# A change to a kernel

A Trainium2 kernel in raw Bass. Each change is traced through the code before it is run; then its result is given, and at the end why.

## The inputs

From the reference program:

~~~python
kernel_name = 'mk_decoder_postln_d2_seqx_r8_daa6f8'
~~~

The reference program's inputs, by name, type and shape:

~~~text
x: float32 [64, 64, 128]
ctx_1024: float32 [64, 64, 128]
mask_BxS2_bk0: bool [64, 64]
L0_attn_Wq: float32 [128, 128]
L0_attn_bq: float32 [128]
L0_attn_Wk: float32 [128, 128]
L0_attn_bk: float32 [128]
L0_attn_Wv: float32 [128, 128]
L0_attn_bv: float32 [128]
L0_attn_Wo: float32 [128, 128]
L0_attn_bo: float32 [128]
L0_attn_rel_bias: float32 [16, 257]
L0_xattn_Wq: float32 [128, 128]
L0_xattn_Wk: float32 [128, 128]
L0_xattn_Wv: float32 [128, 128]
L0_xattn_Wo: float32 [128, 128]
L0_ffn_Ws1: float32 [128, 64]
L0_ffn_Ws2: float32 [64, 128]
L0_ffn_W1: float32 [8, 128, 64]
L0_ffn_W2: float32 [8, 64, 128]
L0_ffn_Wr: float32 [128, 8]
L1_attn_proj_mat: float32 [8, 128]
L1_attn_Wq: float32 [128, 128]
L1_attn_bq: float32 [128]
L1_attn_Wk: float32 [128, 128]
L1_attn_bk: float32 [128]
L1_attn_Wv: float32 [128, 128]
L1_attn_bv: float32 [128]
L1_attn_Wo: float32 [128, 128]
L1_attn_bo: float32 [128]
L1_xattn_g1: float32 [128]
L1_xattn_b1: float32 [128]
L1_xattn_g2: float32 [128]
L1_xattn_b2: float32 [128]
L1_xattn_Wq: float32 [128, 1024]
L1_xattn_Wkv: float32 [128, 2048]
L1_xattn_Wout: float32 [1024, 128]
L1_ffn_norm1_w: float32 [128]
L1_ffn_w1: float32 [512, 128]
L1_ffn_act_scale: float32 [1]
L1_ffn_act_bias: float32 [1]
L1_ffn_norm2_w: float32 [512]
L1_ffn_w2: float32 [128, 512]
~~~

## The kernel

This version passes the check below. Parts that the changes do not touch are left out, as marked.

~~~python
from contextlib import ExitStack
import numpy as np
import concourse.bass as bass
from concourse import mybir
F32 = mybir.dt.float32
BF16 = mybir.dt.bfloat16
I32 = mybir.dt.int32
ALU = mybir.AluOpType
ACT = mybir.ActivationFunctionType
AX = mybir.AxisListType
P = 128
S = 64
B = 64
H = 16
DH = 8
NT = B * S // P
T = 4
G = NT // T
GB = 2 * T
# ... lines 20 to 31 left out
def columns(widths):
    at, where = 0, {}
# ... lines 34 to 37 left out
class Count:
    def __init__(self, i, per):
        self.i, self.per = i, per
    def __call__(self, n):
        assert 1 <= n <= self.per
        return self.i * self.per + n
class Chain:
    def __init__(self, eng, sem, i, per):
        self.eng, self.sem, self.at, self.n = eng, sem, Count(i, per), 0
    def __call__(self, ins):
        self.n += 1
        ins.then_inc(self.sem, 1)
        self.eng.wait_ge(self.sem, self.at(self.n))
class Norm:
    def __init__(self, sb):
        self.sums, self.stats, self.moments = sb("sums", [P, T, P]), sb("stats", [P, T, 6]), sb("mom", [P, T, 2])
def residual_step(nc, c, norm, step, tile, t, branch, x):
    step(nc.vector.tensor_tensor(norm.sums[:, t, :], branch, x, ALU.add))
    step(nc.vector.bn_stats(norm.stats[:, t, :], norm.sums[:, t, :]))
    nc.vector.tensor_scalar(c["stream"][:, bass.ds(tile, 1), :], norm.sums[:, t, :], 1.0, None, ALU.mult)
    return nc.vector.bn_aggr(norm.moments[:, t, :], norm.stats[:, t, :])
def keep_moments(nc, c, norm, i):
    return nc.vector.tensor_scalar(c["moments"][:, bass.ds(i * T, T), :], norm.moments[:, :, :], 1.0, None, ALU.mult)
def attention_phase(nc, ctx, c, name, cross):
    sb = lambda n, shape, dt=F32: ctx.enter_context(nc.sbuf_tensor(f"{name}_{n}", shape, dt))
# ... lines 63 to 65 left out
    stream, moments, rstd, ps = c["stream"], c["moments"], c["rstd"], c["psum"]
    pre = "c_" if cross else "a_"
    scale = float(DH) ** -0.5
    xs = sb("xs", [P, T, P])
# ... lines 70 to 74 left out
    prob = sb("prob", [P, 2, H, S])
    probT = sb("probT", [P, 2, PAIRS, P])
    top = sb("top", [P, 2, H])
# ... lines 78 to 80 left out
    norm = Norm(sb)
# ... lines 82 to 89 left out
        s["ctx_in"] = sem("ctx_in")
        s["cT_sb"] = sem("cT_sb")
        s["cT_ps"] = sem("cT_ps")
    STEPS = (4 if cross else 5) * T
    with nc.Block() as block:
# ... lines 95 to 102 left out
        def _(pe):
            pe.wait_ge(s["v_ones"], 1)
            with pe.Fori(0, G) as i:
# ... lines 106 to 108 left out
                    last = nc.tensor.transpose(ps[:, 0, t * P:(t + 1) * P], xs[:, t, :], k("ident"))
# ... lines 110 to 113 left out
                        last = nc.tensor.transpose(ps[:, 1, t * P:(t + 1) * P], cs[:, t, :], k("ident"))
# ... lines 115 to 132 left out
                def scores(t):
# ... lines 134 to 145 left out
                    pe.wait_ge(s["exped"], per_tile(t + 1))
# ... lines 147 to 166 left out
                        pe.wait_ge(s["tile_done"], per_tile(t))
                    nc.tensor.transpose(ps[:, 7, 0:P], ao[:, t % 2, :], k("ident")).then_inc(s["aoT_ps"], 1)
# ... lines 169 to 208 left out
        def _(dve):
# ... lines 210 to 214 left out
            with dve.Fori(0, G) as i:
                one, per_tile = Count(i, 1), Count(i, T)
                step = Chain(dve, s["steps"], i, STEPS)
# ... lines 218 to 243 left out
                    dve.wait_ge(s["scores"], per_tile(t + 1))
# ... lines 245 to 248 left out
                        step(nc.vector.tensor_tensor(prob[:, t % 2, :, :], sc, c["relbias"][:, :, :], ALU.add))
# ... lines 250 to 253 left out
                def divide(t):
                    dve.wait_ge(s["pv_ps"], per_tile(t + 1))
                    pv = ps[:, 6, 0:PAIRS * VW].rearrange("p (j v) -> p j v", v=VW)
                    step(nc.vector.reciprocal(inv[:, t % 2, :].rearrange("p (j e) -> p j e", e=2), pv[:, :, 2 * DH:VW]))
                    nc.vector.tensor_tensor(
                        ao[:, t % 2, :].rearrange("p (j e d) -> p j e d", e=2, d=DH),
                        pv[:, :, 0:2 * DH].rearrange("p j (e d) -> p j e d", e=2),
                        inv[:, t % 2, :].rearrange("p (j e) -> p j e", e=2).unsqueeze(3).to_broadcast([P, PAIRS, 2, DH]),
                        ALU.mult).then_inc(s["ao_ready"], 1)
# ... lines 263 to 266 left out
                    residual_step(nc, c, norm, step, i * T + t, t, ps[:, 7, P:2 * P], xs[:, t, :]).then_inc(s["tile_done"], 1)
# ... lines 268 to 276 left out
                dve.wait_ge(s["tile_done"], per_tile(T))
# ... lines 278 to 281 left out
        def _(pool):
            with pool.Fori(0, G) as i:
# ... lines 284 to 288 left out
                else:
                    pool.wait_ge(s["xT_ps"], one(1))
                    nc.gpsimd.tensor_tensor(xs[:, :, :], xs[:, :, :], w("a_bo").unsqueeze(1).to_broadcast([P, T, P]),
                                            ALU.add).then_inc(s["bo_added"], 1)
                pool.wait_ge(s["proj_sb"], one(1))
                for t in range(T):
                    if t >= 2:
                        pool.wait_ge(s["scores"], per_tile(t - 1))
# ... lines 297 to 301 left out
                pool.wait_ge(s["turn_done"], one(1))
# ... lines 303 to 305 left out
        last = nc.vector.tensor_scalar(xs[:, t, :], c["stream"][:, bass.ds(tile, 1), :], c["moments"][:, bass.ds(tile, 1), 0],
                                       c["rstd"][:, bass.ds(tile, 1)], ALU.subtract, ALU.mult)
    return last
def experts_phase(nc, ctx, c, name):
    sb = lambda n, shape, dt=F32: ctx.enter_context(nc.sbuf_tensor(f"{name}_{n}", shape, dt))
# ... lines 311 to 313 left out
    w, ps = c["w"], c["psum"]
    E, F = 8, 64
    C = E * F // P
    xs, xT, norm = sb("xs", [P, T, P]), sb("xT", [P, T * P]), Norm(sb)
    logits, best, gap = sb("logits", [P, T, E]), sb("best", [P, T, E]), sb("gap", [P, T])
    chosen, prob = sb("chosen", [P, T, E]), sb("prob", [P, T, E, F], BF16)
    relu, gated, hid = sb("relu", [P, 2, T * P]), sb("gated", [P, 2, T * P]), sb("hid", [P, C + 1, T * P])
    yT = sb("yT", [P, T * P])
    STEPS = 5 + 2 * T
    with nc.Block() as block:
        @block.tensor
        def _(pe):
            pe.wait_ge(s["pad_zero"], 1)
            with pe.Fori(0, G) as i:
                one, up, down = Count(i, 1), Count(i, C + 1), Count(i, C)
                pe.wait_ge(s["staged"], one(1))
                for t in range(T):
                    last = nc.tensor.transpose(ps[:, 0, t * P:(t + 1) * P], xs[:, t, :], c["const"]("ident"))
# ... lines 332 to 342 left out
                def pick(n):
                    if n == 0:
                        pe.wait_ge(s["prob"], one(1))
# ... lines 346 to 366 left out
                    last = nc.tensor.transpose(ps[:, 7, t * P:(t + 1) * P], yT[:, t * P:(t + 1) * P], c["const"]("ident"))
                last.then_inc(s["y_ps"], 1)
                pe.wait_ge(s["turn_done"], one(1))
        @block.scalar
        def _(act):
            with act.Fori(0, G) as i:
                one, up, down = Count(i, 1), Count(i, C + 1), Count(i, C)
                act.wait_ge(s["xT_ps"], one(1))
                nc.scalar.copy(xT[:, :], ps[:, 0, :]).then_inc(s["xT_sb"], 1)
                act.wait_ge(s["gap"], one(1))
                nc.scalar.activation(gap[:, :], gap[:, :], ACT.Exp).then_inc(s["expgap"], 1)
# ... lines 378 to 396 left out
                nc.scalar.copy(yT[:, :], ps[:, 6, :]).then_inc(s["down_sb"], 1)
                act.wait_ge(s["turn_done"], one(1))
        @block.vector
        def _(dve):
            nc.vector.memset(hid[:, C, :], 0.0).then_inc(s["pad_zero"], 1)
            with dve.Fori(0, G) as i:
                one, up, down = Count(i, 1), Count(i, C + 1), Count(i, C)
                step = Chain(dve, s["steps"], i, STEPS)
                stage_tiles(nc, c, xs, i).then_inc(s["staged"], 1)
# ... lines 406 to 416 left out
                nc.vector.tensor_tensor(prob[:, :, :, :], chosen[:, :, :].unsqueeze(3).to_broadcast([P, T, E, F]),
                                        gap[:, :].unsqueeze(2).unsqueeze(3).to_broadcast([P, T, E, F]), ALU.mult).then_inc(s["prob"], 1)
# ... lines 419 to 424 left out
                for t in range(T):
                    if t == 0:
                        dve.wait_ge(s["y_ps"], one(1))
                    residual_step(nc, c, norm, step, i * T + t, t, ps[:, 7, t * P:(t + 1) * P], xs[:, t, :]).then_inc(s["tile_done"], 1)
                dve.wait_ge(s["tile_done"], Count(i, T)(T))
                assert step.n == STEPS, step.n
                keep_moments(nc, c, norm, i).then_inc(s["turn_done"], 1)
                dve.wait_ge(s["turn_done"], one(1))
def fourier_phase(nc, ctx, c, name):
    sb = lambda n, shape, dt=F32: ctx.enter_context(nc.sbuf_tensor(f"{name}_{n}", shape, dt))
# ... lines 435 to 437 left out
    w, ps = c["w"], c["psum"]
# ... lines 439 to 442 left out
    UPG = T * KU + Q4 * 2
    MAGIC = 1.5 * 2.0 ** 23
    TWO_PI, HALF_PI = 6.2831850, 1.5707962
    xs, xT, norm = sb("xs", [P, T, P]), sb("xT", [P, T * P]), Norm(sb)
# ... lines 447 to 454 left out
    oT, yT = sb("oT", [P, Q4, T * P]), sb("yT", [P, T * P])
# ... lines 456 to 458 left out
    STEPS = UPG + 2 * T
    with nc.Block() as block:
        @block.tensor
        def _(pe):
            pe.wait_ge(s["consts"], 6)
            with pe.Fori(0, G) as i:
                one, per_tile, unit, quarter = Count(i, 1), Count(i, T), Count(i, UPG), Count(i, Q4)
                pe.wait_ge(s["staged"], one(1))
                for t in range(T):
                    last = nc.tensor.transpose(ps[:, 6, t * P:(t + 1) * P], xs[:, t, :], c["const"]("ident"))
# ... lines 469 to 514 left out
                            last = nc.tensor.transpose(ps[:, 6 + n // 4, (n % 4) * P:(n % 4 + 1) * P], kvs[:, q, e, :], c["const"]("ident"))
# ... lines 516 to 543 left out
                for par in range(2):
                    for q in range(Q4):
                        if par == 0:
                            pe.wait_ge(s["o_sb"], quarter(q + 1))
                        at = (par * Q4 + q) * P
# ... lines 549 to 551 left out
                last.then_inc(s["y_ps"], 1)
                pe.wait_ge(s["yT_sb"], one(1))
                for t in range(T):
                    last = nc.tensor.transpose(ps[:, 7, t * P:(t + 1) * P], yT[:, t * P:(t + 1) * P], c["const"]("ident"))
                last.then_inc(s["yt_ps"], 1)
                pe.wait_ge(s["turn_done"], one(1))
        @block.scalar
        def _(act):
# ... lines 560 to 563 left out
            with act.Fori(0, G) as i:
                one, per_tile, unit, quarter = Count(i, 1), Count(i, T), Count(i, UPG), Count(i, Q4)
                act.wait_ge(s["xT_ps"], one(1))
                nc.scalar.copy(xT[:, :], ps[:, 6, :]).then_inc(s["xT_sb"], 1)
                act.wait_ge(s["qkv_ps"], one(1))
                nc.scalar.activation(qT[:, :], ps[:, 4, :], ACT.Identity, bias=qb[:, :], scale=turn_scale)
                nc.scalar.activation(kT[:, :], ps[:, 5, :], ACT.Identity, bias=kb[:, :], scale=turn_scale).then_inc(s["qk_sb"], 1)
                def features(n):
# ... lines 572 to 588 left out
                    nc.scalar.activation(cos, view(wrap[:, n % 2, :]), ACT.Sin, bias=half_pi[:, :], scale=-TWO_PI).then_inc(s["feats"], 1)
                for n in range(UPG):
                    features(n)
                    v = n - T * KU
                    if n < T * KU:
                        if n % 2 == 0 and n >= 2:
# ... lines 595 to 598 left out
                            nc.scalar.copy(kvs[:, :, :, :], ps[:, 4:6, :].rearrange("p a (b e m) -> p (a b) e m", b=2, e=2)).then_inc(s["kv_sb"], 1)
                    elif v == 0:
                        act.wait_ge(s["kv_ps"], per_tile(T))
                        act.wait_ge(s["kvT_ps"], per_tile(T - 1))
                        nc.scalar.copy(kvs[:, :, :, :], ps[:, 4:6, :].rearrange("p a (b e m) -> p (a b) e m", b=2, e=2)).then_inc(s["kv_sb"], 1)
                act.wait_ge(s["y_ps"], one(1))
                nc.scalar.activation(yT[:, :].rearrange("p (t b s) -> p b t s", b=2, s=S),
                                     ps[:, 6, :].rearrange("p (b t s) -> p b t s", b=2, s=S), ACT.Identity,
                                     bias=w("f_bo")).then_inc(s["yT_sb"], 1)
                act.wait_ge(s["turn_done"], one(1))
        @block.vector
        def _(dve):
# ... lines 611 to 613 left out
            with dve.Fori(0, G) as i:
                one, per_tile, unit, quarter = Count(i, 1), Count(i, T), Count(i, UPG), Count(i, Q4)
                step = Chain(dve, s["steps"], i, STEPS)
                stage_tiles(nc, c, xs, i).then_inc(s["staged"], 1)
# ... lines 618 to 652 left out
                for t in range(T):
                    if t == 0:
                        dve.wait_ge(s["yt_ps"], one(1))
                    residual_step(nc, c, norm, step, i * T + t, t, ps[:, 7, t * P:(t + 1) * P], xs[:, t, :]).then_inc(s["tile_done"], 1)
                dve.wait_ge(s["tile_done"], per_tile(T))
                assert step.n == STEPS, step.n
                keep_moments(nc, c, norm, i).then_inc(s["turn_done"], 1)
                dve.wait_ge(s["turn_done"], one(1))
        @block.gpsimd
        def _(pool):
            nc.gpsimd.tensor_tensor(projX[:, :, :], w("f_proj").unsqueeze(1).to_broadcast([P, H, M]),
                                    c["const"]("headmask").unsqueeze(2).to_broadcast([P, H, M]), ALU.mult).then_inc(s["consts"], 1)
def latents_phase(nc, ctx, c, name):
# ... lines 666 to 674 stand in the diff
    keep, drop, bias = sb("keep", [P, NT]), sb("drop", [P, NT]), sb("bias", [P, B])
    A, N = sb("A", [P, H, P]), sb("N", [P, H, P])
    ident, ident16 = c["const"]("ident"), c["ident16"]
    ones16, ones32 = sb("ones16", [P, P], BF16), sb("ones32", [P, P])
    with ExitStack() as early:
        load = lambda n, shape, dt=F32: early.enter_context(nc.sbuf_tensor(f"{name}_{n}", shape, dt))
        mats = load("mats", [P, 4, PAIRS, P])
        cs = load("cs", [P, NT, P])
        mask = load("mask", [P, NT + B], mybir.dt.uint8)
        stats = load("stats2", [P, 4, 6])
        xn = load("xn", [P, 4, P])
        momt = load("momt", [P, 4, 2])
        with nc.Block() as block:
            @block.sync
            def _(sp):
                sp.dma_start(mats[:, :, :, :], c["l_mats"]).then_inc(s["mats_in"], 16)
                sp.dma_start(mask[:, :], c["mask"]).then_inc(s["mats_in"], 16)
                sp.dma_start(cs[:, :, :], c["ctx"]).then_inc(s["ctx_in"], 16)
            @block.tensor
            def _(pe):
                pe.wait_ge(s["mats_in"], 32)
                for h in range(H):
# ... lines 697 to 699 left out
                    r = slice(par * S, par * S + S)
                    at = (h % 8 // 2) * P
                    nc.tensor.matmul(ps[:, par, at:at + P], mats[r, 0, h // 2, :], mats[r, 1, h // 2, :], start=True, stop=True)
                    last = nc.tensor.matmul(ps[:, 2 + par, at:at + P], mats[r, 2, h // 2, :], mats[r, 3, h // 2, :], start=True, stop=True)
# ... lines 704 to 706 left out
            def _(act):
                for q in range(2):
                    act.wait_ge(s["ab_ps"], q + 1)
                    for par in range(2):
                        heads = slice(8 * q + par, 8 * q + 8, 2)
                        nc.scalar.activation(A[:, heads, :], ps[:, par, :].rearrange("p (h d) -> p h d", d=P), ACT.Copy,
                                             scale=0.125).then_inc(s["ab_sb"], 1)
                        nc.scalar.copy(N[:, heads, :], ps[:, 2 + par, :].rearrange("p (h d) -> p h d", d=P)).then_inc(s["ab_sb"], 1)
# ... lines 715 to 718 left out
            def _(dve):
                nc.vector.memset(ones16[:, :], 1.0)
                nc.vector.memset(ones32[:, :], 1.0)
                dve.wait_ge(s["mats_in"], 32)
                nc.vector.tensor_scalar(keep[:, :], mask[:, 0:NT], 1.0, None, ALU.mult)
                nc.vector.tensor_scalar(drop[:, :], mask[:, 0:NT], -1.0, 1.0, ALU.mult, ALU.add)
                nc.vector.tensor_scalar(bias[:, :], mask[:, NT:NT + B], 1e30, 1e30, ALU.mult, ALU.subtract)
                dve.wait_ge(s["ctx_in"], 16)
                with dve.Fori(0, NT // 2) as i:
                    step = Chain(dve, s["prep_steps"], i, 3)
                    for u in range(2):
                        tile = i * 2 + u
                        nc.vector.tensor_scalar(xn[:, u, :], c["stream"][:, bass.ds(tile, 1), :], c["moments"][:, bass.ds(tile, 1), 0],
                                                c["rstd"][:, bass.ds(tile, 1)], ALU.subtract, ALU.mult)
                    step(nc.vector.tensor_scalar(xn[:, 2:4, :], cs[:, bass.ds(i * 2, 2), :], 1.0, None, ALU.mult))
                    nc.vector.tensor_scalar(c["stream"][:, bass.ds(i * 2, 2), :], xn[:, 0:2, :], 1.0, None, ALU.mult)
                    for u in range(4):
                        last = nc.vector.bn_stats(stats[:, u, :], xn[:, u, :])
                    step(last)
                    dve.sem_inc(s["taken"], 1)
                    for u in range(4):
                        last = nc.vector.bn_aggr(momt[:, u, :], stats[:, u, :])
                    step(last)
                    nc.vector.tensor_scalar(mom2[:, bass.ds(i * 2, 2), :], momt[:, 0:2, :], 1.0, None, ALU.mult)
                    nc.vector.tensor_scalar(momc[:, bass.ds(i * 2, 2), :], momt[:, 2:4, :], 1.0, None, ALU.mult).then_inc(s["prep"], 1)
                dve.wait_ge(s["prep"], NT // 2)
                nc.vector.tensor_scalar(rstd2[:, :], mom2[:, :, 1], LN_EPS, None, ALU.add)
                nc.vector.tensor_scalar(rstdc[:, :], momc[:, :, 1], LN_EPS, None, ALU.add).then_inc(s["stats2"], 1)
# ... lines 747 to 764 stand in the diff
            sp.dma_start(craw[:, :, :], c["ctx"][:, 0:T, :]).then_inc(s["ctx_in"], 16)
            with sp.Fori(1, G) as i:
                sp.wait_ge(s["scaled"], i)
# ... lines 768 to 775 stand in the diff
                for t in range(T):
# ... lines 777 to 793 stand in the diff
                        last = nc.tensor.matmul(ps[:, j // 4, (j % 4) * P:(j % 4 + 1) * P], th16[:, b, 2 * j:2 * j + 2, :],
# ... lines 795 to 804 stand in the diff
                    pe.wait_ge(s["diag"], batch(b + 1))
# ... lines 806 to 929 stand in the diff
        "mags mag_ps quant ws_ready staged ss1 root1 x_ready x_ps x_sb h_ps r_sb h_sb g_sb ss2 root2 q_ready q_ps q_sb y_ps "
        "tile_done turn_done steps wsteps taken out1").split()}
    w, ps = c["w"], c["psum"]
    HID = 512
    HC = HID // P
    MAGIC = 1.5 * 2.0 ** 23
    EPS_NORM, EPS_Q = 1e-8, 1e-5
    xs, norm = sb("xs", [P, T, P]), Norm(sb)
    wq, wtmp = sb("wq", [P, 2, HID], BF16), sb("wtmp", [P, 2, HID])
    mags, wmean, wscale, ones = sb("mags", [P, 2]), sb("wmean", [P, 2]), sb("wscale", [P, 2]), sb("ones", [P, P])
    sq, ss1, ss2 = sb("sq", [P, T, HID]), sb("ss1", [P, T]), sb("ss2", [P, T])
    xn, amax, xscale, deq = sb("xn", [P, T, P]), sb("amax", [P, T]), sb("xscale", [P, T]), sb("deq", [P, T])
# ... lines 942 to 944 left out
    hi, hiT = sb("hi", [P, T, HID], BF16), sb("hiT", [P, 2, HID], BF16)
    eps = sb("eps", [P, 1])
    raw = [w("b_w1"), w("b_w2")]
    EARLY, STEPS = 4, 2 * (3 + 6) + 3 * T
    def quantise(link, values, out, scales, deqs, biggest, width, weight_mean):
        wide = lambda a: a.unsqueeze(2).to_broadcast([P, T, width])
        link(nc.vector.tensor_reduce(biggest[:, :], values, AX.X, ALU.max, apply_absolute_value=True))
        link(nc.vector.tensor_scalar(biggest[:, :], biggest[:, :], EPS_Q, None, ALU.max))
        link(nc.vector.reciprocal(scales[:, :], biggest[:, :]))
# ... lines 954 to 957 left out
        return nc.vector.tensor_scalar(out, values, MAGIC, MAGIC, ALU.add, ALU.subtract)
    with nc.Block() as block:
        def down(pe, per_tile, t):
# ... lines 961 to 964 left out
            if t == T - 1:
                last.then_inc(s["y_ps"], 1)
        @block.tensor
        def _(pe):
# ... lines 969 to 971 left out
            with pe.Fori(0, G) as i:
# ... lines 973 to 975 left out
                    last = nc.tensor.matmul(ps[:, 0, t * P:(t + 1) * P], xi[:, t, :], c["ident16"][:, :], start=True, stop=True)
# ... lines 977 to 986 left out
                        last = nc.tensor.matmul(ps[:, 5 + t % 2, n * P:(n + 1) * P], hi[:, t, n * P:(n + 1) * P], c["ident16"][:, :],
                                                start=True, stop=True)
# ... lines 989 to 992 left out
                pe.wait_ge(s["turn_done"], one(1))
        @block.scalar
        def _(act):
            with act.Fori(0, G) as i:
                one, per_tile = Count(i, 1), Count(i, T)
                act.wait_ge(s["staged"], one(1))
# ... lines 999 to 1002 left out
                nc.scalar.activation(ss1[:, :], ss1[:, :], ACT.Sqrt, bias=eps[:, :], scale=1.0 / P).then_inc(s["root1"], 1)
                act.wait_ge(s["x_ps"], one(1))
                nc.scalar.copy(xiT[:, :], ps[:, 0, :]).then_inc(s["x_sb"], 1)
# ... lines 1006 to 1017 left out
                nc.scalar.activation(ss2[:, :], ss2[:, :], ACT.Sqrt, bias=eps[:, :], scale=1.0 / HID).then_inc(s["root2"], 1)
                for t in range(T):
                    act.wait_ge(s["q_ps"], per_tile(t + 1))
                    nc.scalar.copy(hiT[:, t % 2, :], ps[:, 5 + t % 2, :]).then_inc(s["q_sb"], 1)
                act.wait_ge(s["turn_done"], one(1))
        @block.vector
        def _(dve):
            early = Chain(dve, s["wsteps"], 0, EARLY)
# ... lines 1026 to 1039 left out
            with dve.Fori(0, G) as i:
                one, per_tile = Count(i, 1), Count(i, T)
                step = Chain(dve, s["steps"], i, STEPS)
                wide = lambda a, n: a.unsqueeze(2).to_broadcast([P, T, n])
                stage_tiles(nc, c, xs, i).then_inc(s["staged"], 1)
# ... lines 1045 to 1048 left out
                quantise(step, xn[:, :, :], xi[:, :, :], xscale, deq, amax, P, wmean[:, 0:1]).then_inc(s["x_ready"], 1)
                for t in range(T):
                    dve.wait_ge(s["h_sb"], per_tile(t + 1))
                    nc.vector.tensor_scalar(hh[:, t, :], r[:, t, :], w("b_as"), w("b_ab"), ALU.mult, ALU.add).then_inc(s["g_sb"], 1)
# ... lines 1053 to 1056 left out
                quantise(step, hn[:, :, :], hi[:, :, :], hscale, deq2, amax2, HID, wmean[:, 1:2]).then_inc(s["q_ready"], 1)
                dve.wait_ge(s["y_ps"], one(1))
                for t in range(T):
                    step(nc.vector.tensor_scalar(xn[:, t, :], ps[:, 7, t * P:(t + 1) * P], deq2[:, t:t + 1], None, ALU.mult))
                    residual_step(nc, c, norm, step, i * T + t, t, xn[:, t, :], xs[:, t, :]).then_inc(s["tile_done"], 1)
                dve.wait_ge(s["tile_done"], per_tile(T))
                assert step.n == STEPS, step.n
                keep_moments(nc, c, norm, i).then_inc(s["turn_done"], 1)
                dve.wait_ge(s["turn_done"], one(1))
def norm_phase(nc, ctx, c, name):
# ... lines 1067 to 1069 left out
    with nc.Block() as block:
        @block.vector
        def _(dve):
            nc.vector.tensor_scalar(rstd[:, :], c["moments"][:, :, 1], LN_EPS, None, ALU.add).then_inc(var_ready, 1)
            dve.wait_ge(root_ready, 1)
            nc.vector.reciprocal(rstd[:, :], rstd[:, :])
# ... lines 1076 to 1079 left out
def output_phase(nc, ctx, c, out):
    normed = c["sem"]("normed")
    stored = c["sem"]("stored")
    y = ctx.enter_context(nc.sbuf_tensor("y_out", [P, NT, P], F32))
    out = out.rearrange("(n k) s d -> (k s) n d", k=2)
    with nc.Block() as block:
        @block.vector
        def _(dve):
            with dve.Fori(0, NT) as i:
                nc.vector.tensor_scalar(y[:, bass.ds(i, 1), :], c["stream"][:, bass.ds(i, 1), :], c["moments"][:, bass.ds(i, 1), 0],
                                        c["rstd"][:, bass.ds(i, 1)], ALU.subtract, ALU.mult).then_inc(normed, 1)
        @block.sync
        def _(sp):
            with sp.Fori(0, G) as i:
                sp.wait_ge(normed, i * T + T)
                sp.dma_start(out[:, bass.ds(i * T, T), :], y[:, bass.ds(i * T, T), :]).then_inc(stored, 16)
# ... lines 1096 to 1105 stand in the diff
            return taken[-1]
        def phase_end():
            nc.clear_and_free_semaphores(taken)
            nc.all_engine_barrier()
# ... lines 1110 to 1133 stand in the diff
            def _(dve):
                nc.vector.memset(c["moments"][:, :, :], 0.0)
                nc.vector.memset(c["rstd"][:, :], 1.0)
        phases = [lambda x: attention_phase(nc, x, c, "a", False), lambda x: attention_phase(nc, x, c, "c", True),
# ... lines 1138 to 1143 stand in the diff
                phase(own)
                norm_phase(nc, own, c, f"n{n}")
                phase_end()
        with ExitStack() as own:
            output_phase(nc, own, c, out)
def laid_out(inp):
    f = {k: np.asarray(v) for k, v in inp.items()}
    col = lambda v: np.reshape(v, (-1, 1))
    rows = lambda v: np.broadcast_to(np.reshape(v, (1, -1)), (P, np.size(v)))
    turned = lambda wt: wt.reshape(H, 2, DH // 2, P)[:, ::-1].reshape(P, P).T
    w = {
        "a_wq": f["L0_attn_Wq"].T, "a_wk": f["L0_attn_Wk"].T, "a_wv": f["L0_attn_Wv"].T, "a_wo": f["L0_attn_Wo"].T,
        "a_bq": col(f["L0_attn_bq"]), "a_bk": col(f["L0_attn_bk"]), "a_bv": rows(f["L0_attn_bv"]), "a_bo": rows(f["L0_attn_bo"]),
# ... lines 1157 to 1165 left out
    w["f_proj"] = np.tile(f["L1_attn_proj_mat"], (H, 1))
# ... lines 1167 to 1197 left out
def kernel(**inputs):
# ... lines 1199 to 1202 left out
    ins = {n: nc.dram_tensor(f"in_{n}", a.shape, mybir.dt.from_np(a.dtype), kind="ExternalInput").ap() for n, a in arrays.items()}
# ... lines 1204 to 1206 left out
~~~

## The check

Each version is built for the chip and then run in the instruction-level simulator with its race detector on. The run must end, and the outputs must be finite and agree with the reference within bounds. A version can fail by a data race, a semaphore race, a deadlock, NaN or inf, wrong values, a read of memory that it has not written, or a refusal by the build. The simulator fills memory that was never written with NaN and refuses most reads of bytes that still belong to an earlier tile.

## Change 1, to the kernel above

~~~diff
--- before.py
+++ after.py
@@ -666,9 +666,9 @@
     sb = lambda n, shape, dt=F32: ctx.enter_context(nc.sbuf_tensor(f"{name}_{n}", shape, dt))
     s = {n: c["sem"](f"{name}_{n}") for n in (
         "mats_in ab_ps ab_sb stats2 root2 ctx_in prep prep_steps consts staged scaled latT_ps latT_sb ctxT_ps XT_sb X_ps X_sb "
-        "th_ps th_sb th16 rough top diag scores exped px_ps px_sb recip y_ps yT_sb yt_ps steps tile_done turn_done pool_steps taken").split()}
+        "th_ps th_sb th16 rough top diag scores exped sums share px_ps px_sb recip y_ps yT_sb yt_ps steps tile_done turn_done pool_steps taken XT16").split()}
     w, ps = c["w"], c["psum"]
-    xs, norm = sb("xs", [P, T, P]), Norm(sb)
+    norm = Norm(sb)
     lat, cx = sb("lat", [P, T, P]), sb("cx", [P, T, P])
     mom2, momc = sb("mom2", [P, NT, 2]), sb("momc", [P, NT, 2])
     rstd2, rstdc = sb("rstd2", [P, NT]), sb("rstdc", [P, NT])
@@ -747,18 +747,20 @@
                 dve.wait_ge(s["root2"], 1)
                 nc.vector.reciprocal(rstd2[:, :], rstd2[:, :])
                 nc.vector.reciprocal(rstdc[:, :], rstdc[:, :])
-    bias_now = sb("bias_now", [P, GB])
+    bias_now = sb("bias_now", [P, 2, GB])
     craw = sb("craw", [P, T, P])
-    gx = sb("gx", [P, 4, T, P])
+    gx = sb("gx", [P, 2, T, P])
     XT, XT16 = sb("XT", [P, GB, 2, S]), sb("XT16", [P, GB, 2 * S], BF16)
     X = sb("X", [P, GB, P])
     th, th16 = sb("th", [P, GB, H, S]), sb("th16", [P, GB, H, S], BF16)
     top, diag = sb("top", [P, 2, PAIRS]), sb("diag", [P, PAIRS, P], BF16)
-    prob = sb("prob", [P, 2, 2, 512])
+    prob = sb("prob", [P, 4, 2, 512])
     recip = sb("recip", [P, 2, 512])
+    share = sb("share", [P, 2, 2, 2, 512])
     px = sb("px", [P, H, GB, S])
     yT = sb("yT", [P, T * P])
     STEPS = 2 * T
+    BP = GB // 2
     with nc.Block() as block:
         @block.sync
         def _(sp):
@@ -768,8 +770,8 @@
                 sp.dma_start(craw[:, :, :], c["ctx"][:, bass.ds(i * T, T), :]).then_inc(s["ctx_in"], 16)
         @block.tensor
         def _(pe):
-            with pe.Fori(0, G) as i:
-                one, batch, head = Count(i, 1), Count(i, GB), Count(i, H)
+            def heads(g):
+                one, head = Count(g, 1), Count(g, H)
                 pe.wait_ge(s["staged"], one(1))
                 for t in range(T):
                     nc.tensor.transpose(ps[:, 0, t * P:(t + 1) * P], lat[:, t, :], ident)
@@ -777,17 +779,22 @@
                     last = nc.tensor.transpose(ps[:, 1, t * P:(t + 1) * P], cx[:, t, :], ident)
                 last.then_inc(s["latT_ps"], 1)
                 pe.wait_ge(s["XT_sb"], one(1))
-                for b in range(GB):
-                    last = nc.tensor.transpose(ps[:, 2 + b // 4, (b % 4) * P:(b % 4 + 1) * P], XT[:, b, :, :], ident)
-                last.then_inc(s["X_ps"], 1)
                 for h in range(H):
                     if h >= 4:
                         pe.wait_ge(s["th_sb"], head(h - 3))
-                    nc.tensor.matmul(ps[:, 4 + h % 4, :], A[:, h, :], XT[:, :, 1, :], start=True, stop=True).then_inc(s["th_ps"], 1)
+                        pe.wait_ge(s["th16"], head(h - 3))
+                    nc.tensor.matmul(ps[:, h % 4, :], A[:, h, :], XT[:, :, 1, :], start=True, stop=True).then_inc(s["th_ps"], 1)
+            def keys_back(g):
+                for b in range(GB):
+                    last = nc.tensor.transpose(ps[:, 4 + b // 4, (b % 4) * P:(b % 4 + 1) * P], XT[:, b, :, :], ident)
+                last.then_inc(s["X_ps"], 1)
+            def main(g):
+                one, batch, head, pair = Count(g, 1), Count(g, GB), Count(g, H), Count(g, BP)
                 def rough(b):
                     if b == 0:
-                        pe.wait_ge(s["X_sb"], one(1))
-                        pe.wait_ge(s["th16"], one(1))
+                        pe.wait_ge(s["th_sb"], head(H))
+                        pe.wait_ge(s["th16"], head(H))
+                        pe.wait_ge(s["XT16"], one(1))
                     else:
                         pe.wait_ge(s["top"], batch(b))
                     for j in range(PAIRS):
@@ -795,10 +802,7 @@
                                                 XT16[:, b, :], start=True, stop=True)
                     last.then_inc(s["rough"], 1)
                 def scores(b):
-                    if b == 0:
-                        pe.wait_ge(s["X_sb"], one(1))
-                        pe.wait_ge(s["th_sb"], head(H))
-                    else:
+                    if b >= 1:
                         pe.wait_ge(s["exped"], batch(b))
                     for q in range(2):
                         nc.tensor.matmul(ps[:, 2 + q, :], XT[:, b, :, :], th[:, b, 8 * q:8 * q + 8, :], start=True, stop=False)
@@ -806,124 +810,210 @@
                     for q in range(2):
                         last = nc.tensor.matmul(ps[:, 2 + q, :], ones16[:, :], diag[:, 4 * q:4 * q + 4, :], start=False, stop=True)
                     last.then_inc(s["scores"], 1)
+                def sums(p):
+                    pe.wait_ge(s["exped"], batch(2 * p + 2))
+                    if p >= 2:
+                        pe.wait_ge(s["recip"], pair(p - 1))
+                    for b in range(2):
+                        for q in range(2):
+                            at = 32 * (2 * b + q)
+                            last = nc.tensor.matmul(ps[at:at + 32, 6 + p % 2, :], ones32[:, 0:32], prob[:, (2 * p + b) % 4, q, :],
+                                                    start=True, stop=True)
+                    last.then_inc(s["sums"], 1)
                 def gather(b):
-                    pe.wait_ge(s["exped"], batch(b + 1))
-                    if b >= 1:
+                    if b == 0:
+                        pe.wait_ge(s["X_sb"], one(1))
+                    else:
                         pe.wait_ge(s["px_sb"], batch(b))
                     for q in range(2):
-                        nc.tensor.matmul(ps[:, 6 + q, :], ones32[:, :], prob[:, b % 2, q, :], start=True, stop=True)
-                    for q in range(2):
-                        last = nc.tensor.matmul(ps[:, 4 + q, :], X[:, b, :], prob[:, b % 2, q, :], start=True, stop=True)
+                        last = nc.tensor.matmul(ps[:, 4 + q, :], X[:, b, :], prob[:, b % 4, q, :], start=True, stop=True)
                     last.then_inc(s["px_ps"], 1)
                 rough(0)
                 for b in range(GB):
                     scores(b)
                     if b + 1 < GB:
                         rough(b + 1)
-                    if b >= 1:
-                        gather(b - 1)
-                gather(GB - 1)
+                    if b % 2 == 0 and b >= 2:
+                        gather(b - 2)
+                    if b % 2 == 1:
+                        sums(b // 2)
+                        if b >= 3:
+                            gather(b - 2)
+                def close(b):
+                    gather(b)
+                return close
+            def finish(g, close):
+                one, batch = Count(g, 1), Count(g, GB)
+                close(GB - 2)
+                close(GB - 1)
                 pe.wait_ge(s["px_sb"], batch(GB))
                 for h in range(H):
-                    last = nc.tensor.matmul(ps[:, 2, :], N[:, h, :], px[:, h, :, :], start=(h == 0), stop=(h == H - 1))
+                    last = nc.tensor.matmul(ps[:, 6, :], N[:, h, :], px[:, h, :, :], start=(h == 0), stop=(h == H - 1))
                 last.then_inc(s["y_ps"], 1)
                 pe.wait_ge(s["yT_sb"], one(1))
                 for t in range(T):
-                    last = nc.tensor.transpose(ps[:, 3, t * P:(t + 1) * P], yT[:, t * P:(t + 1) * P], ident)
+                    last = nc.tensor.transpose(ps[:, 7, t * P:(t + 1) * P], yT[:, t * P:(t + 1) * P], ident)
                 last.then_inc(s["yt_ps"], 1)
-                pe.wait_ge(s["turn_done"], one(1))
+            heads(0)
+            keys_back(0)
+            with pe.Fori(0, G - 1) as g:
+                close = main(g)
+                heads(g + 1)
+                finish(g, close)
+                keys_back(g + 1)
+                pe.wait_ge(s["turn_done"], Count(g, 1)(1))
+            finish(G - 1, main(G - 1))
         @block.scalar
         def _(act):
-            with act.Fori(0, G) as i:
-                one, batch, head = Count(i, 1), Count(i, GB), Count(i, H)
+            def heads(g):
+                one, head = Count(g, 1), Count(g, H)
                 act.wait_ge(s["latT_ps"], one(1))
                 nc.scalar.copy(XT[:, :, 1, :], ps[:, 0, :].rearrange("p (b s) -> p b s", s=S))
                 nc.scalar.copy(XT[:, :, 0, :], ps[:, 1, :].rearrange("p (b s) -> p b s", s=S)).then_inc(s["XT_sb"], 1)
                 for h in range(H):
                     act.wait_ge(s["th_ps"], head(h + 1))
-                    nc.scalar.copy(th[:, :, h, :], ps[:, 4 + h % 4, :].rearrange("p (b s) -> p b s", s=S)).then_inc(s["th_sb"], 1)
+                    nc.scalar.copy(th[:, :, h, :], ps[:, h % 4, :].rearrange("p (b s) -> p b s", s=S)).then_inc(s["th_sb"], 1)
+                    if h == 0:
+                        act.wait_ge(s["XT_sb"], one(1))
+                        nc.scalar.copy(XT16[:, :, :], XT[:, :, :, :].rearrange("p b a s -> p b (a s)")).then_inc(s["XT16"], 1)
+            def main(g):
+                batch = Count(g, GB)
                 for b in range(GB):
                     act.wait_ge(s["scores"], batch(b + 1))
-                    if b >= 2:
-                        act.wait_ge(s["px_ps"], batch(b - 1))
-                    nc.scalar.activation(prob[:, b % 2, :, :], ps[:, 2:4, :], ACT.Exp,
-                                         bias=bias_now[:, b:b + 1]).then_inc(s["exped"], 1)
-                act.wait_ge(s["y_ps"], one(1))
-                nc.scalar.copy(yT[:, :], ps[:, 2, :]).then_inc(s["yT_sb"], 1)
-                act.wait_ge(s["turn_done"], one(1))
+                    if b >= 4:
+                        act.wait_ge(s["px_ps"], batch(b - 3))
+                    nc.scalar.activation(prob[:, b % 4, :, :], ps[:, 2:4, :], ACT.Exp,
+                                         bias=bias_now[:, 0, b:b + 1]).then_inc(s["exped"], 1)
+            def finish(g):
+                act.wait_ge(s["y_ps"], Count(g, 1)(1))
+                nc.scalar.copy(yT[:, :], ps[:, 6, :]).then_inc(s["yT_sb"], 1)
+            heads(0)
+            with act.Fori(0, G - 1) as g:
+                main(g)
+                heads(g + 1)
+                finish(g)
+                act.wait_ge(s["turn_done"], Count(g, 1)(1))
+            main(G - 1)
+            finish(G - 1)
         @block.vector
         def _(dve):
-            with dve.Fori(0, G) as i:
-                one, batch, head = Count(i, 1), Count(i, GB), Count(i, H)
-                step = Chain(dve, s["steps"], i, STEPS)
-                dve.wait_ge(s["ctx_in"], 16 * i + 32)
-                nc.vector.tensor_scalar(xs[:, :, :], c["stream"][:, bass.ds(i * T, T), :], 1.0, None, ALU.mult)
-                nc.vector.tensor_scalar(bias_now[:, :], bias[:, bass.ds(i * GB, GB)], 1.0, None, ALU.mult)
-                for t in range(T):
-                    tile = i * T + t
+            def prepare(g, after):
+                if after is not None:
+                    dve.wait_ge(s["latT_ps"], after)
+                dve.wait_ge(s["ctx_in"], 16 * g + 32)
+                for t in range(T):
+                    tile = g * T + t
                     nc.vector.tensor_scalar(lat[:, t, :], c["stream"][:, bass.ds(tile, 1), :], mom2[:, bass.ds(tile, 1), 0],
                                             rstd2[:, bass.ds(tile, 1)], ALU.subtract, ALU.mult)
                 for t in range(T):
-                    tile = i * T + t
+                    tile = g * T + t
                     last = nc.vector.tensor_scalar(cx[:, t, :], craw[:, t, :], momc[:, bass.ds(tile, 1), 0],
                                                    rstdc[:, bass.ds(tile, 1)], ALU.subtract, ALU.mult)
                 last.then_inc(s["scaled"], 1)
-                dve.wait_ge(s["X_ps"], one(1))
-                nc.vector.tensor_copy(X[:, :, :], ps[:, 2:4, :].rearrange("p a (b d) -> p (a b) d", d=P)).then_inc(s["X_sb"], 1)
+            def heads(g):
+                head = Count(g, H)
+                for h in range(H):
+                    dve.wait_ge(s["th_ps"], head(h + 1))
+                    nc.vector.tensor_copy(th16[:, :, h, :], ps[:, h % 4, :].rearrange("p (b s) -> p b s", s=S)).then_inc(s["th16"], 1)
+            def divide(g, b):
+                batch = Count(g, GB)
+                dve.wait_ge(s["px_ps"], batch(b + 1))
+                dve.wait_ge(s["share"], batch(b + 1))
+                nc.vector.tensor_tensor(px[:, :, b, :], ps[:, 4:6, :].rearrange("p a (h s) -> p (a h) s", s=S),
+                                        share[:, (b // 2) % 2, b % 2, :, :].rearrange("p a (h s) -> p (a h) s", s=S),
+                                        ALU.mult).then_inc(s["px_sb"], 1)
+            def main(g, prepare_next):
+                one, batch, pair = Count(g, 1), Count(g, GB), Count(g, BP)
                 def row_tops(b):
                     dve.wait_ge(s["rough"], batch(b + 1))
                     nc.vector.tensor_reduce(top[:, b % 2, :], ps[:, 0:2, :].rearrange("p a (j n) -> p (a j) n", n=P), AX.X, ALU.max,
                                             negate=True).then_inc(s["top"], 1)
-                def divide(b):
-                    dve.wait_ge(s["px_ps"], batch(b + 1))
-                    nc.vector.reciprocal(recip[:, :, :], ps[:, 6:8, :]).then_inc(s["recip"], 1)
-                    dve.wait_ge(s["recip"], batch(b + 1))
-                    nc.vector.tensor_tensor(px[:, :, b, :], ps[:, 4:6, :].rearrange("p a (h s) -> p (a h) s", s=S),
-                                            recip[:, :, :].rearrange("p a (h s) -> p (a h) s", s=S), ALU.mult).then_inc(s["px_sb"], 1)
+                def invert(p):
+                    dve.wait_ge(s["sums"], pair(p + 1))
+                    if p >= 2:
+                        dve.wait_ge(s["share"], batch(2 * p - 2))
+                    nc.vector.reciprocal(recip[:, p % 2, :], ps[:, 6 + p % 2, :]).then_inc(s["recip"], 1)
                 row_tops(0)
+                dve.wait_ge(s["X_ps"], one(1))
+                nc.vector.tensor_copy(X[:, :, :], ps[:, 4:6, :].rearrange("p a (b d) -> p (a b) d", d=P)).then_inc(s["X_sb"], 1)
+                row_tops(1)
                 for b in range(GB):
-                    if b + 1 < GB:
-                        row_tops(b + 1)
-                    if b >= 1:
-                        divide(b - 1)
-                divide(GB - 1)
+                    if b + 2 < GB:
+                        row_tops(b + 2)
+                    if b % 2 == 0 and b >= 2:
+                        divide(g, b - 2)
+                    if b % 2 == 1:
+                        invert(b // 2)
+                        if b >= 3:
+                            divide(g, b - 2)
+                    if b == 1 and prepare_next:
+                        prepare(g + 1, one(1))
+            def finish(g):
+                step = Chain(dve, s["steps"], g, STEPS)
+                divide(g, GB - 2)
+                divide(g, GB - 1)
                 for t in range(T):
                     if t == 0:
-                        dve.wait_ge(s["yt_ps"], one(1))
-                    residual_step(nc, c, norm, step, i * T + t, t, ps[:, 3, t * P:(t + 1) * P], xs[:, t, :]).then_inc(s["tile_done"], 1)
-                dve.wait_ge(s["tile_done"], Count(i, T)(T))
+                        dve.wait_ge(s["yt_ps"], Count(g, 1)(1))
+                    residual_step(nc, c, norm, step, g * T + t, t, ps[:, 7, t * P:(t + 1) * P],
+                                  c["stream"][:, bass.ds(g * T + t, 1), :]).then_inc(s["tile_done"], 1)
+                dve.wait_ge(s["tile_done"], Count(g, T)(T))
                 assert step.n == STEPS, step.n
-                keep_moments(nc, c, norm, i).then_inc(s["turn_done"], 1)
-                dve.wait_ge(s["turn_done"], one(1))
+                keep_moments(nc, c, norm, g).then_inc(s["turn_done"], 1)
+            prepare(0, None)
+            nc.vector.tensor_scalar(bias_now[:, 0, :], bias[:, 0:GB], 1.0, None, ALU.mult)
+            heads(0)
+            with dve.Fori(0, G - 1) as g:
+                main(g, True)
+                dve.wait_ge(s["exped"], Count(g, GB)(GB))
+                nc.vector.tensor_scalar(bias_now[:, 0, :], bias[:, bass.ds((g + 1) * GB, GB)], 1.0, None, ALU.mult)
+                heads(g + 1)
+                finish(g)
+                dve.wait_ge(s["turn_done"], Count(g, 1)(1))
+            main(G - 1, False)
+            finish(G - 1)
         @block.gpsimd
         def _(pool):
             wide = lambda a: a.unsqueeze(1).to_broadcast([P, T, P])
-            with pool.Fori(0, G) as i:
-                one, batch, head = Count(i, 1), Count(i, GB), Count(i, H)
-                prep = Chain(pool, s["pool_steps"], i, 3)
-                pool.wait_ge(s["scaled"], one(1))
+            def prepare(g):
+                prep = Chain(pool, s["pool_steps"], g, 3)
+                pool.wait_ge(s["scaled"], Count(g, 1)(1))
                 nc.gpsimd.tensor_tensor(gx[:, 0, :, :], lat[:, :, :], wide(w("l_g2")), ALU.mult)
                 prep(nc.gpsimd.tensor_tensor(gx[:, 1, :, :], cx[:, :, :], wide(w("l_g1")), ALU.mult))
                 nc.gpsimd.tensor_tensor(lat[:, :, :], gx[:, 0, :, :], wide(w("l_b2")), ALU.add)
                 prep(nc.gpsimd.tensor_tensor(cx[:, :, :], gx[:, 1, :, :], wide(w("l_b1")), ALU.add))
-                group = lambda a: a[:, bass.ds(i * T, T)].unsqueeze(2).to_broadcast([P, T, P])
-                nc.gpsimd.tensor_tensor(gx[:, 2, :, :], cx[:, :, :], group(keep), ALU.mult)
-                prep(nc.gpsimd.tensor_tensor(gx[:, 3, :, :], lat[:, :, :], group(drop), ALU.mult))
-                nc.gpsimd.tensor_tensor(cx[:, :, :], gx[:, 2, :, :], gx[:, 3, :, :], ALU.add).then_inc(s["staged"], 1)
-                pool.wait_ge(s["XT_sb"], one(1))
-                pool.sem_inc(s["taken"], 1)
-                nc.gpsimd.tensor_copy(XT16[:, :, :], XT[:, :, :, :].rearrange("p b a s -> p b (a s)"))
-                pool.wait_ge(s["th_sb"], head(H))
-                pool.sem_inc(s["taken"], 1)
-                last = nc.gpsimd.tensor_copy(th16[:, :, :, :], th[:, :, :, :])
-                last.then_inc(s["th16"], 1)
+                group = lambda a: a[:, bass.ds(g * T, T)].unsqueeze(2).to_broadcast([P, T, P])
+                nc.gpsimd.tensor_tensor(gx[:, 0, :, :], cx[:, :, :], group(keep), ALU.mult)
+                prep(nc.gpsimd.tensor_tensor(gx[:, 1, :, :], lat[:, :, :], group(drop), ALU.mult))
+                nc.gpsimd.tensor_tensor(cx[:, :, :], gx[:, 0, :, :], gx[:, 1, :, :], ALU.add).then_inc(s["staged"], 1)
+            def main(g, prepare_next):
+                batch, pair = Count(g, GB), Count(g, BP)
+                def spread(p):
+                    pool.wait_ge(s["recip"], pair(p + 1))
+                    if p >= 2:
+                        pool.wait_ge(s["px_sb"], batch(2 * p - 2))
+                    pool.sem_inc(s["taken"], 1)
+                    for b in range(2):
+                        for q in range(2):
+                            at = 32 * (2 * b + q)
+                            last = nc.gpsimd.partition_broadcast(share[:, p % 2, b, q, :], recip[at:at + 1, p % 2, :], P)
+                        last.then_inc(s["share"], 1)
                 for b in range(GB):
                     pool.wait_ge(s["top"], batch(b + 1))
                     if b >= 1:
                         pool.wait_ge(s["scores"], batch(b))
                     nc.gpsimd.tensor_tensor(diag[:, :, :], ident16[:, :].unsqueeze(1).to_broadcast([P, PAIRS, P]),
                                             top[:, b % 2, :].unsqueeze(2).to_broadcast([P, PAIRS, P]), ALU.mult).then_inc(s["diag"], 1)
-                pool.wait_ge(s["turn_done"], one(1))
+                    if b % 2 == 0 and b >= 2:
+                        spread(b // 2 - 1)
+                    if b == 3 and prepare_next:
+                        prepare(g + 1)
+                spread(BP - 1)
+            prepare(0)
+            with pool.Fori(0, G - 1) as g:
+                main(g, True)
+                pool.wait_ge(s["turn_done"], Count(g, 1)(1))
+            main(G - 1, False)
 def bitlinear_phase(nc, ctx, c, name):
     sb = lambda n, shape, dt=F32: ctx.enter_context(nc.sbuf_tensor(f"{name}_{n}", shape, dt))
     s = {n: c["sem"](f"{name}_{n}") for n in (
@@ -1096,10 +1186,14 @@
             sp.wait_ge(stored, 16 * G)
 def build(nc, ins, out, upto=6, start=0):
     where_w, n_w = columns(WEIGHTS)
+    n_early = where_w["l_g1"][0]
     where_c, n_c = columns(CONST)
     with ExitStack() as ctx:
         sb = lambda n, shape, dt=F32: ctx.enter_context(nc.sbuf_tensor(n, shape, dt))
-        weights, const = sb("weights", [P, n_w]), sb("const", [P, n_c])
+        late, const = sb("late_weights", [P, n_w - n_early]), sb("const", [P, n_c])
+        def weight(n):
+            lo, hi = where_w[n]
+            return early[:, lo:hi] if hi <= n_early else late[:, lo - n_early:hi - n_early]
         taken = []
         def semaphore(n):
             taken.append(nc.alloc_semaphore(name=n))
@@ -1110,24 +1204,28 @@
             taken.clear()
         c = {
             "sem": semaphore,
-            "w": lambda n: weights[:, slice(*where_w[n])], "const": lambda n: const[:, slice(*where_c[n])],
+            "w": weight, "const": lambda n: const[:, slice(*where_c[n])],
             "stream": sb("stream", [P, NT, P]), "moments": sb("moments", [P, NT, 2]), "rstd": sb("rstd", [P, NT]),
-            "bq_scaled": sb("bq_scaled", [P, 1]), "relbias": sb("relbias", [P, H, S]), "ident16": sb("ident16", [P, P], BF16),
+            "bq_scaled": sb("bq_scaled", [P, 1]), "ident16": sb("ident16", [P, P], BF16),
             "psum": ctx.enter_context(nc.psum_tensor("psum", [P, 8, 512], F32)),
             "l_mats": ins["l_mats"], "mask": ins["mask"],
             "ctx": ins["ctx"].rearrange("(n k) s d -> (k s) n d", k=2),
         }
         loaded = ctx.enter_context(nc.semaphore("loaded"))
+        early_room = ExitStack()
+        early = early_room.enter_context(nc.sbuf_tensor("early_weights", [P, n_early], F32))
+        c["relbias"] = early_room.enter_context(nc.sbuf_tensor("relbias", [P, H, S], F32))
         with nc.Block() as block:
             @block.sync
             def _(sp):
-                sp.dma_start(weights[:, :], ins["weights"]).then_inc(loaded, 16)
+                sp.dma_start(early[:, :], ins["weights"][:, 0:n_early]).then_inc(loaded, 16)
+                sp.dma_start(late[:, :], ins["weights"][:, n_early:n_w]).then_inc(loaded, 16)
                 sp.dma_start(c["stream"][:, :, :], ins["x"].rearrange("(n k) s d -> (k s) n d", k=2)).then_inc(loaded, 16)
             @block.scalar
             def _(act):
                 act.dma_start(const[:, :], ins["const"]).then_inc(loaded, 16)
                 act.dma_start(c["relbias"][:, :, :], ins["relbias"]).then_inc(loaded, 16)
-                act.wait_ge(loaded, 64)
+                act.wait_ge(loaded, 80)
                 nc.scalar.copy(c["ident16"][:, :], c["const"]("ident"))
                 nc.scalar.mul(c["bq_scaled"][:, :], c["w"]("a_bq"), float(DH) ** -0.5)
             @block.vector
@@ -1138,6 +1236,8 @@
                   lambda x: experts_phase(nc, x, c, "e"), lambda x: fourier_phase(nc, x, c, "f"),
                   lambda x: latents_phase(nc, x, c, "l"), lambda x: bitlinear_phase(nc, x, c, "b")]
         for n, phase in enumerate(phases[:upto]):
+            if n == 4:
+                early_room.close()
             if n < start:
                 continue
             with ExitStack() as own:
~~~

### Trace

1. The hunks in order:
 - Names: `sums`, `share` and `XT16` are added; `xs` goes.
 - Buffers: `bias_now` gains a dimension, `gx` goes 4→2, `prob` 2→4, and `share` is new.
 - PE: split into `heads` (banks 0-3), `keys_back` (4-5), `main` (rough 0-1, scores 2-3, gather 4-5, sums 6-7) and `finish` (6, 7), with group g+1's heads inside turn g.
 - ACT: `XT16` moves here.
 - DVE: `th16` moves here; `prepare`, `invert` and `divide` are separate.
 - Pool: `spread` uses `partition_broadcast`.
 - `build`: weights split into early and late; `early_room` closes at `n == 4`; `loaded` waits for 80.

2. Build hunk. Five DMAs at 16 each give 80, matching `act.wait_ge(loaded, 80)`. `early` and `relbias` are entered after every persistent tensor and closed before `own` of n=4, following the previous `phase_end()` barrier. The latents and bitlinear phases must use late columns only. The order of `WEIGHTS` is left out, so names beyond `l_g1` cannot be checked.

3. Space. Growth per partition is prob +8192, share +16384, bias_now +32, xs −2048, gx −4096: 18464 bytes. `relbias` returns 4096 and the early weights an unseen amount. The visible large tensors of the phase plus `stream` come to about 178 KB of roughly 208 KiB; const and the late weights are unseen. No overflow is shown.

4. Start-up. G = 32/4 = 8. `prepare(0, None)` waits `ctx_in` ≥ 32 (cs, then craw). For g+1 it waits 16(g+1)+32, which the sync loop's DMA supplies after `scaled` reaches g+1. Could `lat`/`cx` be overwritten early? `dve.wait_ge(s["latT_ps"], after)` with one(1) shows group g's transposes done, and Pool's reads came before `staged`.

5. Pool `prepare`. `gx` slots 0 and 1 are rewritten after the second `prep(...)` wait, which covers the earlier Pool reads. Three links match `Chain(..., 3)`.

6. Heads. PE puts lat and cx into banks 0 and 1. Old readers: `scores(7)` waited `diag` 8, which needs `top` 8, so DVE is finished with 0-1; `sums(3)` waited `exped` 8, so ACT is finished with 2-3. Matmul h writes bank h%4; from h=4 both `th_sb` and `th16` at h−3 are awaited. XT, th and XT16 are rewritten after `latT_ps` or `th_ps` of g+1, and matmuls complete in program order, so rough and scores of g are finished. `XT16` reads XT after ACT's own `XT_sb` wait.

7. Does ACT collide with DVE there? Both wait `th_ps` head(h+1) and then read `ps[:, h % 4, :]`, with nothing ordering one against the other. The Trainium skill's PSUM page states that ScalarE and VectorE reads of one bank × quadrant at once raise a collision, reads against reads included. Both only read, so no byte is altered by either. This is a hardware hazard on the printed lines; whether the check counts two reads as a conflict is not shown. It stays open.

8. Main, banks and order. PE: rough0; scores0, rough1; scores1, rough2, sums0; scores2, rough3, gather0; scores3, rough4, sums1, gather1; and so on. `rough(0)` waits all `th_sb` and `th16`, freeing 0-3, so `scores(0)` without a wait is covered. `row_tops(b+2)` rewrites top slot b%2: rough(b+2) follows scores(b+1), which waited diag b+2, so Pool's read of that slot is over.

9. First-trip deadlock. DVE b=1 wants rough(3), which needs scores(2), which needs diag 3; Pool issues that before `spread(0)`. Then invert(0) has sums 1. Pool gets recip 1, spreads, and does diag 4. DVE b=2 gets rough(4) from PE b=3, ahead of gather(1), which waits px_sb 1; divide(0) supplies it with share 1 and px_ps 1.

10. Middle and end. Pool b=3 `prepare` waits `scaled` from DVE b=1. PE b=5 gather(3) waits px_sb 3 from DVE b=4; PE b=6 gather(4) waits px_sb 4 from DVE b=5. ACT b=7 waits px_ps 4 from gather(3). Pool spread(2) waits recip 3 and px_sb 2. After main, PE heads needs `staged`, already given; divides 6 and 7 follow DVE heads just as gathers 6 and 7 follow PE heads. No cycle.

11. Ring slots. prob slot b%4: `px_ps` b−3 shows gather(b−4) done, and its sums came earlier on PE. recip slot: `share` 2p−2 means spread(p−2) is done. share slot: `px_sb` 2p−2 means both old divides are done. sums bank: `recip` p−1. On the next trip `turn_done` covers the first use of each slot. Each holds.

12. Finish. y uses bank 6 after px_sb 8, behind invert(2); yt uses bank 7 behind invert(3). keys_back writes 4-5 after px_sb 8, and gather(0) waits `X_sb`. `bias_now` is rewritten after `exped` 8; ACT's next read follows scores, behind DVE's later `th16`.

13. Values. Sums of batch b, half q land on partitions 32(2b+q) = 0, 32, 64, 96, legal column-tile starts with 32 columns. Every row of a strip holds the same total; `recip[at:at + 1, ...]` takes its first. All 128 partitions are written before `reciprocal`. The Trainium skill does not describe `partition_broadcast`, so its source-partition rule is unverified.

14. `residual_step` now gets `c["stream"][:, bass.ds(...), :]`, [P,1,P], beside [P,P] in `tensor_tensor`. The same element run is addressed; `tensor_scalar` elsewhere takes that pairing, while `tensor_tensor` is unproven. The sum is read before stream is rewritten, the chain waiting between.

15. The last turn drops the `turn_done` wait. The Block boundary follows; the earlier Block likewise ends on an unsignalled `reciprocal(rstdc...)` read by the next Block's DVE code, so the boundary carries that order.

16. Weighing: no deadlock, stale slot or wrong index was found. The riskiest new access is the paired ACT/DVE read of bank h%4; both reads precede the next write through the `th_sb` and `th16` waits. A conflict report there would be met first if reads count; the builder's acceptance of the broadcast and the operand shape is the second risk. The forecast leans to a pass.

Verdict before the run: it passes the check (chance of passing: 60 in 100).

### Result

The version failed with a data race.

~~~text
PsumBankConflict: PSUM bank conflict (core 0): Activation READ(psum) and the earlier DVE READ(psum) both use PSUM bank 0, partitions 0-31, and nothing orders them: the earlier instruction is DVE instruction #1902 and engine Activation is only synchronized with DVE instructions through #1900.
Prior Instruction I-3436 : DVE TensorCopy wait:S[l_th_ps]>=1 out=[dt.bfloat16@l_th16_set:[[8192, 128], [1024, 8], [1, 64]]] in=[dt.float32@psum_set:[[4096, 128], [1, 512]]]  update:S[l_th16]++1
Current Instruction I-3245 : ACT TensorCopy wait:S[l_th_ps]>=1 out=[dt.float32@l_th_set:[[8192, 128], [1024, 8], [1, 64]]] in=[dt.float32@psum_set:[[4096, 128], [1, 512]]]  update:S[l_th_sb]++1
~~~

## Trying a fix

Step 7 found this. DVE's I-3436 (#1902) and ACT's I-3245 are the `h == 0` copies into `th16` and `th`; both wait only `l_th_ps` ≥ 1. Activation knows DVE through #1900, so bank 0's reads are unordered. DVE must wait on `th_sb` instead.

~~~diff
--- before.py
+++ after.py
@@ -914,5 +914,5 @@
                 head = Count(g, H)
                 for h in range(H):
-                    dve.wait_ge(s["th_ps"], head(h + 1))
+                    dve.wait_ge(s["th_sb"], head(h + 1))
                     nc.vector.tensor_copy(th16[:, :, h, :], ps[:, h % 4, :].rearrange("p (b s) -> p b s", s=S)).then_inc(s["th16"], 1)
             def divide(g, b):
~~~

`th_sb` at head(h+1) follows both the matmul and ACT's read, so DVE reads bank h%4 alone; the next matmul there still waits for `th16`. No cycle: ACT's copy h+4 needs `th16` h+1, which needs only `th_sb` h+1. No other ACT/DVE pair shares a bank unordered in the printed lines. The build accepted the operand shapes, but `partition_broadcast` from partitions 32, 64 and 96 has not been shown to run correctly. Chance of passing: 77 in 100.

The patched version failed with a data race.

~~~text
RaceCondition: Serialization hazard (Pool instruction with Q7 core 0 reading SBUF partitions 32-47 then Pool instruction with Q7 core 2 reading SBUF partitions 32-47): the earlier instruction is Pool instruction #115 and engine Pool is only synchronized with Pool instructions through #112 when the current instruction issues; two Q7 cores both reading, or both writing, the same 16 SBUF partitions at the same time can corrupt data and hang the Pool engine (seen on trn2 hardware). Make the Pool engine wait for the earlier instruction's completion before it issues the current one.
Earlier instruction:
I-3908 :  PL PartitionBroadcast out=[dt.float32@l_share_set+512:[[4096, 128], [1, 512]]] in=[dt.float32@l_recip_set+32768:[[1024, 1], [1, 512]]] isa_opcode=240 verify=True op_name=PartitionBroadcast _channels=128  update:S[l_share]++1
Current instruction:
[cut]
~~~

### A second try, on top of the first

The PSUM conflict is gone; another fault that it hid now shows. I-3908, Pool #115, reads `recip` at +32768, which is partition 32 at 1024 elements each: the broadcast with b=0, q=1. Core 0, counted from that start, reads 32-47. The current instruction is cut. Core 2 on 32-47 means an operand from partition 0, so it is likely the `diag` product of b=3, after `spread(0)`. Its `scores` wait proves only `diag` 3, likely #112. The broadcasts from 64 and 96 clash likewise with cores 4 and 6. Pool must await its broadcasts: `share` reaches 2p+2 after `spread(p)`. Waiting inside `spread` covers all four calls. Beforehand, `recip` p+1 already proves the preceding `diag` complete, through `row_tops(2p+3)` or, for p=3, `sums(3)`.

~~~diff
--- before.py
+++ after.py
@@ -999,4 +999,5 @@
                             last = nc.gpsimd.partition_broadcast(share[:, p % 2, b, q, :], recip[at:at + 1, p % 2, :], P)
                         last.then_inc(s["share"], 1)
+                    pool.wait_ge(s["share"], batch(2 * p + 2))
                 for b in range(GB):
                     pool.wait_ge(s["top"], batch(b + 1))
~~~

Each pair adds two to `share`, so the waits are 2, 4, 6 and 8 per turn, all from Pool's own earlier calls; no cycle arises and `Count` accepts 8. Broadcasts within a pair read distinct strips through core 0 and write from partition 0, so they need no wait between them. The unrun remainder, above all the broadcast's source partition, values and the group overlap, still carries risk. Chance of passing: 77 in 100.

The patched version passed the check.

Both reported faults are gone. The patch cures them: the copies of a bank now follow one another, and `diag` follows the broadcasts. It gives up the overlap of the two PSUM reads and of `spread` with the next Pool work. The wait after `spread(3)` adds order that `turn_done` or the Block's end already gives. PE's `th_sb` wait is now covered by `th16`. The first edit alone left the Pool fault, and the second edit alone was not run; the patched version was not run on a chip.

## Why change 1 failed

Two rules decide the case. By the Trainium skill's PSUM page, two engines may not access one bank and quadrant at once, two reads included. PE's `th_sb` and `th16` waits order both reads before the next write, not one read against the other. Before the change only ACT read these products from PSUM, and Pool made `th16` from SBUF.

The second rule is in the check's message: two Q7 cores must not both read, or both write, the same 16 partitions at once. The Trainium skill's GPSIMD page explains the overlap: a core starts the next Pool instruction when its own share of the last one is finished. Before the change the phase's printed Pool operands covered all partitions, and no broadcast started at 32, 64 or 96, so each core kept its own strip.

A chip can be harmed by either. The PSUM page measures ScalarE against VectorE reads raising `PSUM_COLLISION`, mostly with wrong data for the readers. The message says that the Pool clash can corrupt data and hang the engine.

The trace in hindsight. Step 7 named the exact pair and cited the rule, then left it open: "whether the check counts two reads as a conflict is not shown". The first result shows that it does. The page's rule with the twin `th_ps` waits was enough to call the pair a fault and to weigh against a pass.

Step 7's "Both only read, so no byte is altered by either" also misleads, since colliding readers mostly get wrong data. Step 16 leaned on the `th_sb` and `th16` waits, which guard only the next write.

Step 11's "Each holds" covers the reuse of slots, but no step asked which Q7 core reads `recip[at:at + 1, ...]` beside the next `diag` product. The first try's run failed on such a read. Its message is cut before the current instruction, so that this is the `diag` product is inferred from core 2 reading partitions 32-47 and from the code's order. Its forecast doubted the broadcast only for running correctly from partitions 32, 64 and 96, and did not count the cores. Steps 13 and 14 doubted the source partitions and the `stream` operand; the patched version keeps both and passed.

To carry over. When a change moves a copy to another engine that reads PSUM, check that something orders that read against every other engine's read or write of the same bank and quadrant. A shared wait on the producer, or a wait that guards the next write, does not order two readers. When a Pool operand starts past partition 0, count its cores from there. Look for a Pool wait or an explicit drain that orders it against each earlier or later Pool instruction in which a different core also reads the same 16 partitions that it reads, or also writes those that it writes; the wait may prove the earlier one's completion through other engines.
